# A change to a kernel

A Trainium2 kernel in raw Bass. Each change is traced through the code before it is run; then its result is given, and at the end why.

## The inputs

From the reference program:

~~~python
kernel_name = 'mk_cond_resid_d2_seqx_r2_6c9119'
~~~

The reference program's inputs, by name, type and shape:

~~~text
x: float32 [8, 1024, 512]
cond_1024: float32 [8, 512]
L0_cond_base_up: float32 [512, 512]
L0_cond_base_down: float32 [512, 512]
L0_cond_ln_gamma: float32 [512]
L0_cond_ln_beta: float32 [512]
L0_cond_W1: float32 [512, 512]
L0_cond_bias1: float32 [512]
L0_cond_W2: float32 [512, 16384]
L0_cond_bias2: float32 [16384]
L1_cond_Wx: float32 [512, 2048]
L1_cond_Wh: float32 [512, 2048]
L1_cond_b: float32 [2048]
~~~

## The kernel

This version passes the check below. Parts that the changes do not touch are left out, as marked.

~~~python
from contextlib import ExitStack
import concourse.bass as bass
from concourse import mybir
ALU = mybir.AluOpType
ACT = mybir.ActivationFunctionType
F32 = mybir.dt.float32
F16 = mybir.dt.float16
U32 = mybir.dt.uint32
AX_X = mybir.AxisListType.X
RMAX = bass.bass_isa.ReduceOp.max
P = 128
LN_EPS = 1e-5
H_SCALE = 2.0 ** 15
W_TOP = 2.0 ** 14
MAX_FLOOR = 2.0 ** -40
EXPONENT_BITS = 0x7F800000
def lowrank_mixer_then_lstm(nc, x, cond, base_up, base_down, ln_gamma, ln_beta, W1, bias1,
                            W2, bias2, Wx, Wh, b, out):
    NB, T, D = x.shape
    KC = D // P
    G = Wh.shape[1] // D
    R = W2.shape[1] // D // 4
    NG4 = G * D
    TB = 32
    NBLK = T // TB
    NCB = G * KC
    TOK = NB * TB
    TT = TOK // P
    BPT = NB // TT
    WCH = W2.shape[1] // 512
    DBL = 512 // R
    BR = NB * R
    assert (NB, KC, G, R, NCB, TT) == (8, 4, 4, 8, 16, 2) and D == 512
    adapt_dram = nc.dram_tensor("adapt_scratch", [WCH, NB, R, DBL], F32).ap()
    def lanes(w):
        return [w[P * q:P * (q + 1), :].rearrange("(B p) n -> p B n", p=32) for q in range(KC)]
    def in_lanes(ap):
        return ap.rearrange("a (q B p) -> a q B p", q=KC, B=KC)
    def lane_view(ap):
        return ap.rearrange("a (B q p) -> a q B p", q=KC, B=KC)
    with ExitStack() as ctx:
        def sb(name, shape, dt):
            return ctx.enter_context(nc.sbuf_tensor(name, shape, dt))
        def sem(name):
            return ctx.enter_context(nc.semaphore(name))
        banks = [ctx.enter_context(nc.psum_tensor(f"bank{i}", [P, 512], F32)) for i in range(8)]
        pace = {e: sem(f"pace_{e}") for e in ("sp", "pool", "dve")}
        ident = sb("ident", [P, P], F32)
        wh_hi = sb("wh_hi", [P, KC, NG4], F16)
        wh_lo = sb("wh_lo", [P, KC, NG4], F16)
        wx_l = sb("wx_l", [P, KC, NCB, P], F32)
        based = sb("based", [P, KC, D], F32)
        baseu = sb("baseu", [P, KC, D], F32)
        a2_c = sb("a2_c", [P, KC, BR], F32)
        b1_c = sb("b1_c", [P, KC, BR], F32)
        b2_t = sb("b2_t", [2 * BR, D], F32)
        a1_t = sb("a1_t", [2 * BR, D], F32)
        own = sb("own", [2 * BR, NB, TB], F32)
        bias_z = sb("bias_z", [P, NCB], F32)
        h0_z = sb("h0_z", [P, NCB, NB], F32)
        w_scale = sb("w_scale", [P, 1], F32)
        w_scale_h = sb("w_scale_h", [P, 1], F32)
        gate_scale = sb("gate_scale", [P, 1], F32)
        z_units = sb("z_units", [P, 1], F32)
        arena = sb("arena", [P, 24200], F32)
        at = [0]
        def take(parts, *dims):
            n = 1
            for d in dims:
                n *= d
            v = arena[0:parts, at[0]:at[0] + n]
            at[0] += n
            if len(dims) == 1:
                return v
            names = "abcd"[:len(dims)]
            return v.rearrange(f"z ({' '.join(names)}) -> z {' '.join(names)}", **dict(zip(names[1:], dims[1:])))
        wh32 = take(P, KC, NG4)
        wx32 = take(P, KC, NG4)
        bup = take(P, KC, D)
        w1_sb = take(P, KC, D)
        cond_sb = take(NB, D)
        cond_l = take(NB, D)
        gam = take(NB, D)
        bet = take(NB, D)
        cn = take(NB, D)
        cT = take(P, KC, NB)
        condT = take(P, KC, NB)
        b1_sb = take(P, KC)
        brow = take(NCB, P)
# ... lines 90 to 98 left out
        h0_t = take(P, 2, 8, 32)
        hidT = sb("hidT", [P, KC, NB], F32)
        ld_cond = sem("ld_cond")
        ld_small = sem("ld_small")
        ld_bias = sem("ld_bias")
        ld_w1 = sem("ld_w1")
        ld_wh = sem("ld_wh")
        ld_wx = sem("ld_wx")
        ld_bup = sem("ld_bup")
        ld_based = sem("ld_based")
        ident_zero = sem("ident_zero")
        ident_ok = sem("ident_ok")
        own_step = sem("own_step")
        ld_own = sem("ld_own")
        wx_ok = sem("wx_ok")
        ln_step = sem("ln_step")
        sdev_ok = sem("sdev_ok")
        cn_ok = sem("cn_ok")
        cT_ps = sem("cT_ps")
# ... lines 118 to 120 left out
        hid_ps = sem("hid_ps")
        hid_ok = sem("hid_ok")
        bup_ps = sem("bup_ps")
        bup_ok = sem("bup_ok")
        wmax_ok = sem("wmax_ok")
        wmax_all = sem("wmax_all")
        ws_step = sem("ws_step")
        whi_ok = sem("whi_ok")
        wlo_ok = sem("wlo_ok")
        bz_ok = sem("bz_ok")
        h0_zero = sem("h0_zero")
        h0_tr = sem("h0_tr")
        cond_l_ok = sem("cond_l_ok")
        h0_ps = sem("h0_ps")
        h0_ok = sem("h0_ok")
        with nc.Block() as block:
            @block.sync
            def _(sp):
                sp.dma_start(cond_sb, cond).then_inc(ld_cond, 16)
                sp.dma_start(gam, ln_gamma.partition_broadcast(NB)).then_inc(ld_small, 16)
                sp.dma_start(bet, ln_beta.partition_broadcast(NB)).then_inc(ld_small, 16)
                sp.dma_start(w1_sb, W1.rearrange("(c p) n -> p c n", p=P)).then_inc(ld_w1, 16)
                sp.dma_start(bup, base_up.rearrange("(c p) n -> p c n", p=P)).then_inc(ld_bup, 16)
                for q, rows in enumerate(lanes(Wh)):
                    sp.dma_start(wh32[32 * q:32 * q + 32], rows).then_inc(ld_wh, 16)
                for q, rows in enumerate(lanes(Wx)):
                    sp.dma_start(wx32[32 * q:32 * q + 32], rows).then_inc(ld_wx, 16)
                for q, rows in enumerate(lanes(base_down)):
                    sp.dma_start(based[32 * q:32 * q + 32], rows).then_inc(ld_based, 16)
                sp.wait_ge(ld_wx, 16 * KC)
                sp.wait_ge(ld_based, 16 * KC)
            @block.gpsimd
            def _(pool):
                nc.gpsimd.memset(ident[:], 0.0).then_inc(ident_zero, 1)
                pool.wait_ge(ident_zero, 1)
                nc.gpsimd.affine_select(out=ident[:], in_=ident[:], compare_op=ALU.not_equal, fill=1.0,
                                        base=0, pattern=[[-1, P]], channel_multiplier=1).then_inc(ident_ok, 1)
                nc.gpsimd.memset(own[0:BR], 1.0).then_inc(own_step, 1)
                pool.wait_ge(own_step, 1)
                nc.gpsimd.affine_select(out=own[0:BR], in_=own[0:BR], compare_op=ALU.is_ge, fill=0.0, base=0,
                                        pattern=[[-R, NB], [0, TB]], channel_multiplier=1).then_inc(own_step, 1)
                pool.wait_ge(own_step, 2)
                nc.gpsimd.affine_select(out=own[0:BR], in_=own[0:BR], compare_op=ALU.is_ge, fill=0.0, base=R - 1,
                                        pattern=[[R, NB], [0, TB]], channel_multiplier=-1).then_inc(own_step, 1)
                pool.wait_ge(own_step, 3)
                pool.dma_start(own[BR:2 * BR], own[0:BR]).then_inc(ld_own, 16)
                with nc.allow_non_contiguous_dma("512 bias values, once"):
                    pool.dma_start(b1_sb, bias1.rearrange("(c p) -> p c", p=P)).then_inc(ld_bias, 16)
                bv = b.rearrange("(g q h c p) -> h c g q p", g=G, q=KC, h=2, c=2)
                for h in range(2):
                    for c in range(2):
                        pool.dma_start(brow[8 * h + c:8 * h + c + 7:2, :].rearrange("g (q p) -> g q p", q=KC),
                                       bv[h, c]).then_inc(ld_bias, 16)
                pool.wait_ge(wmax_ok, 5)
                nc.gpsimd.partition_all_reduce(wexp, winv, P, RMAX).then_inc(wmax_all, 1)
                pool.wait_ge(ld_own, 16)
            @block.vector
            def _(dve):
                nc.vector.memset(banks[2][:], 0.0)
                nc.vector.memset(banks[3][:], 0.0).then_inc(h0_zero, 1)
                dve.wait_ge(ld_cond, 16)
                nc.vector.tensor_copy(lane_view(cond_l), in_lanes(cond_sb)).then_inc(cond_l_ok, 1)
                nc.vector.bn_stats(stats, cond_sb).then_inc(ln_step, 1)
                dve.wait_ge(ln_step, 1)
                nc.vector.bn_aggr(mv, stats).then_inc(ln_step, 1)
                dve.wait_ge(ln_step, 2)
                nc.vector.tensor_scalar(veps, mv[:, 1:2], LN_EPS, None, ALU.add).then_inc(ln_step, 1)
                dve.wait_ge(sdev_ok, 1)
                nc.vector.reciprocal(rstd, sdev).then_inc(ln_step, 1)
                dve.wait_ge(ln_step, 4)
                nc.vector.tensor_scalar(newt[:, 0:1], rstd, rstd, veps, ALU.mult, ALU.mult).then_inc(ln_step, 1)
                dve.wait_ge(ln_step, 5)
                nc.vector.tensor_scalar(newt[:, 1:2], newt[:, 0:1], -0.5, 1.5, ALU.mult, ALU.add).then_inc(ln_step, 1)
                dve.wait_ge(ln_step, 6)
                nc.vector.tensor_scalar(rstd, rstd, newt[:, 1:2], None, ALU.mult).then_inc(ln_step, 1)
                dve.wait_ge(ln_step, 7)
                nc.vector.tensor_scalar(cn, cond_sb, mv[:, 0:1], rstd, ALU.subtract, ALU.mult).then_inc(ln_step, 1)
                dve.wait_ge(ln_step, 8)
                dve.wait_ge(ld_small, 16 * 2)
                nc.vector.tensor_tensor(cn, cn, gam, ALU.mult).then_inc(ln_step, 1)
                dve.wait_ge(ln_step, 9)
                nc.vector.tensor_tensor(cn, cn, bet, ALU.add).then_inc(cn_ok, 1)
                dve.wait_ge(condT_ps, 1)
                nc.vector.tensor_copy(condT, banks[1][:, 0:KC * NB].rearrange("p (c n) -> p c n", c=KC)).then_inc(condT_ok, 1)
                dve.wait_ge(cT_ps, 1)
                nc.vector.tensor_copy(cT, banks[0][:, 0:KC * NB].rearrange("p (c n) -> p c n", c=KC)).then_inc(cT_ok, 1)
                for lc in range(KC):
                    dve.wait_ge(bup_ps, lc + 1)
                    nc.vector.tensor_scalar(lane_view(baseu[:, lc, :]), in_lanes(banks[4 + lc][:]), H_SCALE, None,
                                            ALU.mult).then_inc(bup_ok, 1)
                dve.wait_ge(ld_wh, 16 * KC)
                for kb in range(KC):
                    nc.vector.tensor_reduce(wmax[:, kb:kb + 1], wh32[:, kb, :], AX_X, ALU.max,
                                            apply_absolute_value=True).then_inc(wmax_ok, 1)
                dve.wait_ge(wmax_ok, 4)
                nc.vector.tensor_reduce(winv, wmax, AX_X, ALU.max).then_inc(wmax_ok, 1)
                dve.wait_ge(wmax_all, 1)
                nc.vector.tensor_scalar(wexp, wexp, MAX_FLOOR, None, ALU.max).then_inc(ws_step, 1)
                dve.wait_ge(ws_step, 1)
                nc.vector.tensor_scalar(wexp.bitcast(U32), wexp.bitcast(U32), EXPONENT_BITS, None,
# ... lines 221 to 223 left out
                dve.wait_ge(ws_step, 3)
                nc.vector.tensor_scalar(w_scale[:], winv, W_TOP, None, ALU.mult).then_inc(ws_step, 1)
                nc.vector.tensor_scalar(w_scale_h[:], winv, 0.5 * W_TOP, None, ALU.mult).then_inc(ws_step, 1)
                nc.vector.tensor_scalar(z_units[:], winv, W_TOP * H_SCALE, None, ALU.mult).then_inc(ws_step, 1)
                nc.vector.tensor_scalar(gate_scale[:], wexp, 1.0 / (W_TOP * H_SCALE), None, ALU.mult).then_inc(ws_step, 1)
                dve.wait_ge(ws_step, 7)
                for kb in range(KC):
                    for lo, hi, sc in ((0, 3 * D, w_scale_h), (3 * D, 4 * D, w_scale)):
                        nc.vector.tensor_scalar(wh_hi[:, kb, lo:hi], wh32[:, kb, lo:hi], sc[:, 0:1], None,
                                                ALU.mult).then_inc(whi_ok, 1)
                for kb in range(KC):
                    dve.wait_ge(whi_ok, 2 * kb + 2)
                    for lo, hi, sc in ((0, 3 * D, w_scale_h), (3 * D, 4 * D, w_scale)):
                        nc.vector.scalar_tensor_tensor(out=wh_lo[:, kb, lo:hi], in0=wh32[:, kb, lo:hi], scalar=sc[:, 0:1],
                                                       in1=wh_hi[:, kb, lo:hi], op0=ALU.mult,
                                                       op1=ALU.subtract).then_inc(wlo_ok, 1)
                nc.vector.tensor_scalar(bias_z[:], banks[1][:, 64:64 + NCB], z_units[:, 0:1], None,
                                        ALU.mult).then_inc(bz_ok, 1)
                dve.wait_ge(bz_ok, 1)
                for half in range(2):
                    nc.vector.tensor_scalar(bias_z[:, 8 * half:8 * half + 6], bias_z[:, 8 * half:8 * half + 6], 0.5, None,
                                            ALU.mult).then_inc(bz_ok, 1)
                dve.wait_ge(h0_ps, 1)
                for half in range(2):
                    nc.vector.transpose(h0_t[:, half].rearrange("p a b -> p (a b)"), banks[2 + half][:, 0:256]).then_inc(h0_tr, 1)
                dve.wait_ge(h0_tr, 2)
                for half in range(2):
                    nc.vector.tensor_scalar(h0_z[:, 8 * half:8 * half + 6, :], h0_t[:, half, 0:6, 0:NB], z_units[:, 0:1], 0.5,
                                            ALU.mult, ALU.mult).then_inc(h0_ok, 1)
                    nc.vector.tensor_scalar(h0_z[:, 8 * half + 6:8 * half + 8, :], h0_t[:, half, 6:8, 0:NB],
                                            z_units[:, 0:1], None, ALU.mult).then_inc(h0_ok, 1)
            @block.scalar
            def _(act):
                act.wait_ge(ln_step, 3)
                nc.scalar.activation(sdev, veps, ACT.Sqrt).then_inc(sdev_ok, 1)
                act.wait_ge(ld_bias, 16 * 5)
                for i in range(KC):
                    act.wait_ge(hid_ps, i + 1)
                    nc.scalar.activation(hidT[:, i, :], banks[0][:, 64 + i * NB:64 + (i + 1) * NB], ACT.Gelu,
                                         bias=b1_sb[:, i:i + 1]).then_inc(hid_ok, 1)
                act.wait_ge(ld_wx, 16 * KC)
                for kb in range(KC):
                    for g in range(G):
                        for half in range(2):
                            cb = 8 * half + 2 * g
                            src = wx32[:, kb, g * D:(g + 1) * D].rearrange("p (q h c l) -> p h c q l", q=KC, h=2, c=2)
                            nc.scalar.activation(wx_l[:, kb, cb:cb + 2, :].rearrange("p c (q l) -> p c q l", q=KC),
                                                 src[:, half], ACT.Copy, scale=0.5 if g < 3 else 1.0).then_inc(wx_ok, 1)
            @block.tensor
            def _(pe):
                pe.wait_ge(ident_ok, 1)
                pe.wait_ge(cond_l_ok, 1)
                for B in range(KC):
                    mm = nc.tensor.transpose(banks[1][:, B * NB:(B + 1) * NB], cond_l[:, B * P:(B + 1) * P], ident[0:NB, 0:NB])
                pe.wait_ge(ld_bias, 16 * 5)
                nc.tensor.transpose(banks[1][:, 64:64 + NCB], brow, ident[0:NCB, 0:NCB]).then_inc(condT_ps, 1)
                pe.wait_ge(ld_bup, 16)
                for lc in range(KC):
                    for kc in range(KC):
                        mm = nc.tensor.transpose(banks[4 + lc][:, kc * P:(kc + 1) * P], bup[:, kc, lc * P:(lc + 1) * P],
                                                 ident[:])
                    mm.then_inc(bup_ps, 1)
                pe.wait_ge(cn_ok, 1)
                for c in range(KC):
                    mm = nc.tensor.transpose(banks[0][:, c * NB:(c + 1) * NB], cn[:, c * P:(c + 1) * P], ident[0:NB, 0:NB])
                mm.then_inc(cT_ps, 1)
                pe.wait_ge(cT_ok, 1)
                pe.wait_ge(ld_w1, 16)
                for i in range(KC):
                    if i:
                        pe.wait_ge(hid_ok, i)
                    for c in range(KC):
                        mm = nc.tensor.matmul(banks[0][:, 64 + i * NB:64 + (i + 1) * NB], w1_sb[:, c, i * P:(i + 1) * P], cT[:, c, :],
                                              start=(c == 0), stop=(c == KC - 1))
                    mm.then_inc(hid_ps, 1)
                pe.wait_ge(condT_ok, 1)
                pe.wait_ge(ld_wh, 16 * KC)
                pe.wait_ge(h0_zero, 1)
                for half in range(2):
                    for kb in range(KC):
                        for q in range(KC):
                            mm = nc.tensor.matmul(
                                banks[2 + half][32 * q:32 * q + NB, 0:256], condT[:, kb, :],
                                wh32[:, kb, :].rearrange("p (g q c) -> p g q c", g=G, q=KC)[:, :, q, 64 * half:64 * half + 64],
                                start=(kb == 0), stop=(kb == KC - 1), tile_position=(0, 32 * q))
                mm.then_inc(h0_ps, 1)
        at[0] = 0
        NW = 4
        w2_sb = [take(P, KC, 512) for _ in range(NW)]
        b2_sb = [take(NB, 512) for _ in range(NW)]
        ad_sb = [take(NB, R, DBL) for _ in range(NW)]
        ld_w2 = [sem(f"ld_w2_{i}") for i in range(NW)]
        ad_ps = sem("ad_ps")
        ad_ok = sem("ad_ok")
        st_ad = [sem(f"st_ad_{i}") for i in range(NW)]
        w2_v = W2.rearrange("(c p) (w n) -> w p c n", p=P, n=512)
        bias2_v = bias2.rearrange("(w n) -> w n", n=512)
        with nc.Block() as block:
            @block.sync
            def _(sp):
                for i in range(NW):
                    sp.dma_start(w2_sb[i], w2_v[i]).then_inc(ld_w2[i], 16)
                    sp.dma_start(b2_sb[i], bias2_v[i].partition_broadcast(NB)).then_inc(ld_w2[i], 16)
                with sp.Fori(1, WCH // NW) as r:
                    for i in range(NW):
                        sp.wait_ge(ad_ok, (r - 1) * NW + (i + 1))
                        sp.sem_inc(pace["sp"], 1)
                        sp.dma_start(w2_sb[i], w2_v[bass.ds(r * NW + i, 1)].rearrange("a p c n -> p (a c) n")).then_inc(ld_w2[i], 16)
                        sp.dma_start(b2_sb[i], bias2_v[bass.ds(r * NW + i, 1), :].rearrange("a n -> (a n)").partition_broadcast(NB)
                                     ).then_inc(ld_w2[i], 16)
            @block.tensor
            def _(pe):
                def turn(r, first):
                    for i in range(NW):
                        pe.wait_ge(ld_w2[i], r * 32 + 32)
                        if i == 0 and not first:
                            pe.wait_ge(ad_ok, r * NW)
                        for c in range(KC):
                            mm = nc.tensor.matmul(banks[i][0:NB, :], hidT[:, c, :], w2_sb[i][:, c, :],
                                                  start=(c == 0), stop=(c == KC - 1))
                        mm.then_inc(ad_ps, 1)
                turn(0, True)
                with pe.Fori(1, WCH // NW) as r:
                    turn(r, False)
            @block.vector
            def _(dve):
                def turn(r, first):
                    for i in range(NW):
                        dve.wait_ge(ad_ps, r * NW + (i + 1))
                        if not first:
                            dve.wait_ge(st_ad[i], r * 16)
                        nc.vector.tensor_tensor(ad_sb[i].rearrange("b r d -> b d r"),
                                                banks[i][0:NB, :].rearrange("b (d r) -> b d r", r=R),
                                                b2_sb[i].rearrange("b (d r) -> b d r", r=R), ALU.add).then_inc(ad_ok, 1)
                turn(0, True)
                with dve.Fori(1, WCH // NW) as r:
                    turn(r, False)
            @block.scalar
            def _(act):
                with act.Fori(0, WCH // NW) as r:
                    for i in range(NW):
                        act.wait_ge(ad_ok, r * NW + (i + 1))
                        act.dma_start(adapt_dram[bass.ds(r * NW + i, 1)].rearrange("a b r d -> (a b) r d"),
                                      ad_sb[i]).then_inc(st_ad[i], 16)
                for i in range(NW):
                    act.wait_ge(st_ad[i], 16 * WCH // NW)
        at[0] = 0
        a2_t = take(BR, D)
        b1_t = take(BR, D)
        a1_raw = take(2 * BR, D)
        ld_nat = sem("ld_nat")
        ld_lane = sem("ld_lane")
        fac_ps = sem("fac_ps")
        fac_ok = sem("fac_ok")
        a1_ok = sem("a1_ok")
        with nc.Block() as block:
            @block.sync
            def _(sp):
                ad_v = adapt_dram.rearrange("(j q h) b r (c p) -> j h c (b r) q p", j=4, q=KC, c=2)
                for j, dst in ((1, b1_t), (3, b2_t[0:BR]), (3, b2_t[BR:2 * BR])):
                    sp.dma_start(dst.rearrange("r (w d) -> r w d", d=DBL),
                                 adapt_dram[8 * j:8 * j + 8].rearrange("w b r d -> (b r) w d")).then_inc(ld_nat, 16)
                for j, dst in ((2, a2_t), (0, a1_raw[0:BR]), (0, a1_raw[BR:2 * BR])):
                    for B in range(KC):
                        sp.dma_start(dst[:, B * P:(B + 1) * P].rearrange("r (q p) -> r q p", q=KC),
                                     ad_v[j, B // 2, B % 2]).then_inc(ld_lane, 16)
                sp.wait_ge(ld_nat, 16 * 3)
                sp.wait_ge(ld_lane, 16 * 3 * KC)
            @block.tensor
            def _(pe):
                pe.wait_ge(ld_nat, 16 * 3)
                pe.wait_ge(ld_lane, 16 * 3 * KC)
                for k in range(KC):
                    mm = nc.tensor.transpose(banks[0][:, k * BR:(k + 1) * BR], a2_t[:, k * P:(k + 1) * P], ident[0:BR, 0:BR])
                mm.then_inc(fac_ps, 1)
                for k in range(KC):
                    mm = nc.tensor.transpose(banks[1][:, k * BR:(k + 1) * BR], b1_t[:, k * P:(k + 1) * P], ident[0:BR, 0:BR])
                mm.then_inc(fac_ps, 1)
            @block.vector
            def _(dve):
                for i, dst in enumerate((a2_c, b1_c)):
                    dve.wait_ge(fac_ps, i + 1)
                    nc.vector.tensor_copy(dst[:], banks[i][:, 0:KC * BR].rearrange("p (k r) -> p k r", k=KC)).then_inc(fac_ok, 1)
                dve.wait_ge(ld_lane, 16 * 3 * KC)
                nc.vector.tensor_scalar(a1_t[:], a1_raw, H_SCALE, None, ALU.mult).then_inc(a1_ok, 1)
        at[0] = 0
        XS = 4
        xz = take(P, NCB, NB, 2 * TB)
        x2s = take(P, XS * KC, TOK)
        hs = take(P, KC, NB, 2 * TB)
        xn = take(P, TT, D)
        xl = take(P, TT, D)
        xT = take(P, KC, TOK)
        midT = take(P, KC, TOK)
# ... lines 418 to 432 left out
        def pair(name):
            return [sem(f"{name}0"), sem(f"{name}1")]
# ... lines 435 to 476 left out
        def mix_out(i):
            return mix_bank[i % 3]
        UM_AT, MID_AT, VM_AT, OUT_AT, MIX_END = 3, 4, 17, 18, 31
        TERMS = KC + 1
        def terms(base, s):
            return [i for i in range(TERMS * KC) if base + 2 * i // 3 == s]
        def last_step(base, k):
            return base + 2 * (TERMS * k + TERMS - 1) // 3
        with nc.Block() as block:
            @block.sync
            def _(sp):
                def load_x(m):
                    for bt in range(NB):
                        sp.dma_start(xn[TB * (bt % BPT):TB * (bt % BPT + 1), bt // BPT, :],
                                     x_v[bass.ds(m & (NBLK - 1), 1), bt].rearrange("m t d -> (m t) d")).then_inc(ld_xn, 16)
                def store_y(n, tt):
                    sp.wait_ge(y_ok, n * (TT * KC) + (tt * KC + KC + 1))
                    sp.sem_inc(pace["sp"], 1)
                    for i in range(BPT):
                        sp.dma_start(out_v[bass.ds((n + NBLK - 1) & (NBLK - 1), 1), tt * BPT + i].rearrange(
                            "m t d -> (m t) d"), y_n[tt][TB * i:TB * (i + 1), :]).then_inc(st_y, 16)
                    sp.wait_ge(st_y, n * (16 * NB) + 16 * BPT * (tt + 1))
                    sp.sem_inc(y_free[tt], 1)
                load_x(0)
                for m in range(1, 4):
                    sp.wait_ge(xl_ok, TT * m)
                    load_x(m)
                for tt in range(TT):
                    sp.sem_inc(y_free[tt], 1)
                with sp.Fori(0, NBLK) as n:
                    store_y(n, 0)
                    sp.wait_ge(xl_ok, n * TT + TT * 4)
                    sp.sem_inc(pace["sp"], 1)
                    load_x(n + 4)
                    store_y(n, 1)
                for tt in range(TT):
                    store_y(NBLK, tt)
                sp.wait_ge(ld_xn, 16 * NB * (NBLK + 4))
                sp.wait_ge(st_y, 16 * NB * (NBLK + 1))
            @block.gpsimd
            def _(pool):
                def x_lane(m, tt):
                    if tt == 0:
                        pool.wait_ge(ld_xn, m * (16 * NB) + 16 * NB)
                        if not isinstance(m, int) or m > 0:
                            pool.wait_ge(xT_ps, m * KC)
                        pool.sem_inc(pace["pool"], 1)
                    nc.gpsimd.tensor_copy(lane_view(xl[:, tt, :]), in_lanes(xn[:, tt, :])).then_inc(xl_ok, 1)
                def y_sum(n, k):
                    tt, B = k // KC, k % KC
                    if k == 0:
                        pool.wait_ge(hs_ok, n * TB + 2)
                    pool.wait_ge(y_ps, n * (TT * KC) + (k + 1))
                    nc.gpsimd.tensor_tensor(
                        y_t.rearrange("p (b t) -> p b t", t=TB),
                        hs_t[:, B * NB + tt * BPT:B * NB + (tt + 1) * BPT, bass.ds(((n + 1) & 1) * TB, TB)],
                        x2s_t[:, bass.ds(((n + 3) & (XS - 1)) * (KC * NB) + (B * NB + tt * BPT), BPT), :],
                        ALU.add).then_inc(y_add, 1)
                def keep_h(s, pos, t):
                    pool.wait_ge(h32_ok[0], t + 1)
                    pool.wait_ge(h32_ok[1], t + 1)
                    pool.sem_inc(pace["pool"], 1)
                    nc.gpsimd.tensor_copy(hs[:, :, :, bass.ds(pos, 1)].rearrange("p c b t -> p c (b t)"),
                                          hc[:, s & 1]).then_inc(hs_ok, 1)
                for m in range(3):
                    for tt in range(TT):
                        x_lane(m, tt)
                pool.wait_ge(state_ok, 7)
                pool.sem_inc(hs_ok, 2)
                with pool.Fori(0, NBLK) as n:
                    for s in range(TB):
                        if s % KC == 0:
                            y_sum(n, s // KC)
                        if s % KC == 2 and s // KC in (1, 3):
                            x_lane(n + 3, s // (2 * KC))
                        keep_h(s, (n & 1) * TB + s, n * TB + s)
                for k in range(TT * KC):
                    y_sum(NBLK, k)
            @block.tensor
            def _(pe):
                def mix(m, s):
                    if s < 2:
                        for B in (2 * s, 2 * s + 1):
# ... lines 560 to 566 left out
                            for tt in range(TT):
                                mm = nc.tensor.transpose(mix_out(B)[:, tt * P:(tt + 1) * P],
                                                         xl[:, tt, B * P:(B + 1) * P], ident[:])
                            mm.then_inc(xT_ps, 1)
                    if s == UM_AT:
                        pe.wait_ge(xT_ok, m * KC + KC)
                        for B in range(KC):
                            part = slice(BR * (B % 2), BR * (B % 2) + BR)
                            mm = nc.tensor.matmul(mix_out(4)[part, 0:TOK], a2_c[:, B, :], xT[:, B, :],
                                                  start=(B < 2), stop=(B >= 2), tile_position=(0, BR * (B % 2)))
                        mm.then_inc(um_ps, 1)
                    for i in terms(MID_AT, s):
                        lc, term = i // TERMS, i % TERMS
# ... lines 580 to 586 left out
                        else:
                            if lc == 0:
                                pe.wait_ge(um_ok, m + 1)
                            nc.tensor.matmul(mix_out(5 + lc)[:, 0:TOK], b2_t[:, lc * P:(lc + 1) * P],
                                             um.rearrange("p b t -> p (b t)"), start=False,
                                             stop=True).then_inc(mid_ps, 1)
                    if s == VM_AT:
                        pe.wait_ge(mid_ok, m * KC + KC)
                        for lc in range(KC):
                            part = slice(BR * (lc % 2), BR * (lc % 2) + BR)
                            mm = nc.tensor.matmul(mix_out(9)[part, 0:TOK], b1_c[:, lc, :], midT[:, lc, :],
                                                  start=(lc < 2), stop=(lc >= 2), tile_position=(0, BR * (lc % 2)))
                        mm.then_inc(vm_ps, 1)
                    for i in terms(OUT_AT, s):
                        B, term = i // TERMS, i % TERMS
# ... lines 602 to 608 left out
                        else:
                            if B == 0:
                                pe.wait_ge(vm_ok, m + 1)
                            nc.tensor.matmul(mix_out(10 + B)[:, 0:TOK], a1_t[:, B * P:(B + 1) * P],
                                             vm.rearrange("p b t -> p (b t)"), start=False,
                                             stop=True).then_inc(out_ps, 1)
                def project(m, s):
                    turn, kb = s // KC, s % KC
                    if kb == 0 and (turn > 0 or not isinstance(m, int) or m > 0):
                        pe.wait_ge(proj_ok, m * NCB + 2 * turn)
                    if s == 0:
                        pe.wait_ge(x2_ok, m * KC + KC)
# ... lines 621 to 627 left out
                def turn_y(n, k):
                    pe.wait_ge(y_add, n * (TT * KC) + (k + 1))
                    pe.wait_ge(y_ok, n * (TT * KC) + (k + 1))
                    nc.tensor.transpose(y_bank[:, 0:P], y_t, ident[:]).then_inc(y_ps, 1)
                def recur(parity, n_half, chunks, start=False, stop=False):
                    for kb in chunks:
                        for part in range(2):
                            for q in range(KC):
                                mm = nc.tensor.matmul(
                                    z_bank[n_half][32 * q:32 * q + 2 * NB, 0:256], h_st[:, parity, kb, :],
                                    wh_v[part][:, kb, :, q, 64 * n_half:64 * n_half + 64],
                                    start=(start and kb == chunks[0] and part == 0),
                                    stop=(stop and kb == chunks[-1] and part == 1), tile_position=(0, 32 * q))
                    return mm
# ... lines 642 to 671 left out
                def mix(m, s):
                    for B in (2 * s, 2 * s + 1) if s < 2 else ():
                        act.wait_ge(xT_ps, m * KC + (B + 1))
                        nc.scalar.activation(xT[:, B, :], mix_out(B)[:, 0:TOK], ACT.Copy).then_inc(xT_ok, 1)
                    for lc in range(KC):
                        if s == last_step(MID_AT, lc):
                            act.wait_ge(mid_ps, m * KC + (lc + 1))
                            nc.scalar.activation(midT[:, lc, :], mix_out(5 + lc)[:, 0:TOK], ACT.Gelu).then_inc(mid_ok, 1)
                def take_projection(m, turn):
                    for i in range(2):
                        cb = 2 * turn + i
                        act.wait_ge(proj_ps, m * NCB + (cb + 1))
                        nc.scalar.activation(xz[:, cb, :, bass.ds((m & 1) * TB, TB)],
                                             proj_bank[i][:, 0:TOK].rearrange("p (b t) -> p b t", t=TB), ACT.Identity,
                                             bias=bias_z[:, cb:cb + 1], scale=proj_s).then_inc(proj_ok, 1)
                def xz_step(pos):
                    nc.scalar.activation(xc[:], xz[:, :, :, bass.ds(pos, 1)].rearrange("p a b t -> p a (b t)"),
                                         ACT.Copy).then_inc(xc_ok, 1)
                def take_y(n, k):
                    tt, B = k // KC, k % KC
                    act.wait_ge(y_ps, n * (TT * KC) + (k + 2))
                    if B == 0:
                        act.wait_ge(y_free[tt], n + 1)
                    nc.scalar.activation(y_n[tt].rearrange("a (q B p) -> a B q p", q=KC, B=KC)[:, B],
                                         y_bank[:, 0:P].rearrange("a (q p) -> a q p", q=KC), ACT.Copy,
                                         scale=1.0 / H_SCALE).then_inc(y_ok, 1)
# ... lines 698 to 745 left out
                def to_lanes(half, t):
                    dve.wait_ge(z_ps[half], t + 1)
                    nc.vector.transpose(zt[half][:].rearrange("p a b -> p (a b)"),
                                        z_bank[half][:, 0:256]).then_inc(zt_ok[half], 1)
                def add_projection(half, t):
                    dve.wait_ge(zt_ok[half], t + 1)
                    nc.vector.tensor_tensor(u[half][:], zt[half][:, :, 0:NB],
                                            xc[:, 8 * half:8 * half + 8, :], ALU.add).then_inc(u_ok[half], 1)
                def add_low(half, t):
                    dve.wait_ge(u_ok[half], t + 1)
                    nc.vector.tensor_tensor(z[half][:], zt[half][:, :, NB:2 * NB], u[half][:],
                                            ALU.add).then_inc(z_ok[half], 1)
                def cell_parts(half, t):
                    dve.wait_ge(gt_ok[half], t + 1)
                    nc.vector.scalar_tensor_tensor(out=parts[half][:], in0=gt[half][:, 0:4, :], scalar=1.0,
                                                   in1=gt[half][:, 6:10, :], op0=ALU.add,
                                                   op1=ALU.mult).then_inc(parts_ok[half], 1)
                def new_cell(half, t):
                    dve.wait_ge(parts_ok[half], t + 1)
                    nc.vector.scalar_tensor_tensor(out=cell2[half], in0=parts[half][:, 2:4, :], scalar=0.5,
                                                   in1=parts[half][:, 0:2, :], op0=ALU.mult,
                                                   op1=ALU.add).then_inc(cell_ok[half], 1)
                def new_h(half, par, t):
                    ch = slice(2 * half, 2 * half + 2)
                    dve.wait_ge(tc_ok[half], t + 1)
                    nc.vector.tensor_tensor(h_st[:, 1 - par, ch, 0:NB], os_[half][:], tc[half][:], ALU.mult)
                    nc.vector.tensor_tensor(hc[:, par, ch, :], os_[half][:], tc[half][:],
                                            ALU.mult).then_inc(h32_ok[half], 1)
                def h_rest(half, par, t):
                    ch = slice(2 * half, 2 * half + 2)
                    dve.wait_ge(h32_ok[half], t + 1)
                    nc.vector.tensor_tensor(h_st[:, 1 - par, ch, NB:2 * NB], hc[:, par, ch, :],
                                            h_st[:, 1 - par, ch, 0:NB], ALU.subtract).then_inc(h_ok[half], 1)
# ... lines 779 to 814 left out
_INS = ['x', 'cond_1024', 'L0_cond_base_up', 'L0_cond_base_down', 'L0_cond_ln_gamma', 'L0_cond_ln_beta',
        'L0_cond_W1', 'L0_cond_bias1', 'L0_cond_W2', 'L0_cond_bias2', 'L1_cond_Wx', 'L1_cond_Wh', 'L1_cond_b']
_OUTS = [((8, 1024, 512), 'float32')]
def kernel(**inputs):
# ... lines 819 to 824 left out
    for name in _INS:
        a = _np.ascontiguousarray(inputs[name])
        arrays[f"in_{name}_dram"] = a
        args.append(nc.dram_tensor(f"in_{name}_dram", a.shape, _mybir.dt.from_np(a.dtype), kind="ExternalInput").ap())
    for i, (shape, dtype) in enumerate(_OUTS):
        dt = _mybir.dt.from_np(_np.dtype(dtype))
        args.append(nc.dram_tensor(f"out_{i}_dram", shape, dt, kind="ExternalOutput").ap())
# ... lines 832 to 836 left out
~~~

## The check

Each version is built for the chip and then run in the instruction-level simulator with its race detector on. The run must end, and the outputs must be finite and agree with the reference within bounds. A version can fail by a data race, a semaphore race, a deadlock, NaN or inf, wrong values, a read of memory that it has not written, or a refusal by the build. The simulator fills memory that was never written with NaN and refuses most reads of bytes that still belong to an earlier tile.

## Change 1, to the kernel above

~~~diff
--- before.py
+++ after.py
@@ -27,11 +27,9 @@
     TOK = NB * TB
     TT = TOK // P
     BPT = NB // TT
-    WCH = W2.shape[1] // 512
-    DBL = 512 // R
+    WT = 4 * KC
     BR = NB * R
     assert (NB, KC, G, R, NCB, TT) == (8, 4, 4, 8, 16, 2) and D == 512
-    adapt_dram = nc.dram_tensor("adapt_scratch", [WCH, NB, R, DBL], F32).ap()
     def lanes(w):
         return [w[P * q:P * (q + 1), :].rearrange("(B p) n -> p B n", p=32) for q in range(KC)]
     def in_lanes(ap):
@@ -62,7 +60,7 @@
         w_scale_h = sb("w_scale_h", [P, 1], F32)
         gate_scale = sb("gate_scale", [P, 1], F32)
         z_units = sb("z_units", [P, 1], F32)
-        arena = sb("arena", [P, 24200], F32)
+        arena = sb("arena", [P, 27400], F32)
         at = [0]
         def take(parts, *dims):
             n = 1
@@ -75,9 +73,16 @@
             names = "abcd"[:len(dims)]
             return v.rearrange(f"z ({' '.join(names)}) -> z {' '.join(names)}", **dict(zip(names[1:], dims[1:])))
         wh32 = take(P, KC, NG4)
-        wx32 = take(P, KC, NG4)
-        bup = take(P, KC, D)
-        w1_sb = take(P, KC, D)
+        wx32 = wh32
+        NW = 3
+        w2_sb = [take(P, KC, P * R) for _ in range(NW)]
+        bup, w1_sb = (w2_sb[2][:, 2 * i:2 * i + 2, :].rearrange("p a (b n) -> p (a b) n", b=2) for i in range(2))
+        fac = take(P, WT, BR)
+        bias_u = take(P, WT, R)
+        a2_n = take(P, KC, BR)
+        a1_n = take(P, KC, 2, BR)
+        b2_n = take(P, KC, 2, BR)
+        a2_t = take(BR, D)
         cond_sb = take(NB, D)
         cond_l = take(NB, D)
         gam = take(NB, D)
@@ -105,6 +110,13 @@
         ld_wh = sem("ld_wh")
         ld_wx = sem("ld_wx")
         ld_bup = sem("ld_bup")
+        ld_bias2 = sem("ld_bias2")
+        ld_w2 = [sem(f"ld_w2_{i}") for i in range(NW)]
+        ad_ps = sem("ad_ps")
+        ad_ok = sem("ad_ok")
+        fac_ok = sem("fac_ok")
+        fac_ps = sem("fac_ps")
+        lane_ok = sem("lane_ok")
         ld_based = sem("ld_based")
         ident_zero = sem("ident_zero")
         ident_ok = sem("ident_ok")
@@ -133,6 +145,7 @@
         cond_l_ok = sem("cond_l_ok")
         h0_ps = sem("h0_ps")
         h0_ok = sem("h0_ok")
+        w2_v = W2.rearrange("(c p) (w n) -> w p c n", p=P, n=P * R)
         with nc.Block() as block:
             @block.sync
             def _(sp):
@@ -143,11 +156,21 @@
                 sp.dma_start(bup, base_up.rearrange("(c p) n -> p c n", p=P)).then_inc(ld_bup, 16)
                 for q, rows in enumerate(lanes(Wh)):
                     sp.dma_start(wh32[32 * q:32 * q + 32], rows).then_inc(ld_wh, 16)
-                for q, rows in enumerate(lanes(Wx)):
-                    sp.dma_start(wx32[32 * q:32 * q + 32], rows).then_inc(ld_wx, 16)
+                for i in range(2):
+                    sp.dma_start(w2_sb[i], w2_v[i]).then_inc(ld_w2[i], 16)
+                sp.wait_ge(hid_ps, KC)
+                sp.wait_ge(bup_ps, KC)
+                sp.dma_start(w2_sb[2], w2_v[2]).then_inc(ld_w2[2], 16)
                 for q, rows in enumerate(lanes(base_down)):
                     sp.dma_start(based[32 * q:32 * q + 32], rows).then_inc(ld_based, 16)
-                sp.wait_ge(ld_wx, 16 * KC)
+                with sp.Fori(1, WT // NW) as r:
+                    for i in range(NW):
+                        sp.wait_ge(ad_ps, r * NW + (i + 1 - NW))
+                        sp.sem_inc(pace["sp"], 1)
+                        sp.dma_start(w2_sb[i], w2_v[bass.ds(r * NW + i, 1)].rearrange("a p c n -> p (a c) n")
+                                     ).then_inc(ld_w2[i], 16)
+                sp.wait_ge(ad_ps, WT - NW)
+                sp.dma_start(w2_sb[0], w2_v[WT - 1]).then_inc(ld_w2[0], 16)
                 sp.wait_ge(ld_based, 16 * KC)
             @block.gpsimd
             def _(pool):
@@ -171,9 +194,16 @@
                     for c in range(2):
                         pool.dma_start(brow[8 * h + c:8 * h + c + 7:2, :].rearrange("g (q p) -> g q p", q=KC),
                                        bv[h, c]).then_inc(ld_bias, 16)
+                pool.dma_start(bias_u, bias2.rearrange("(w p r) -> p w r", p=P, r=R)).then_inc(ld_bias2, 16)
                 pool.wait_ge(wmax_ok, 5)
                 nc.gpsimd.partition_all_reduce(wexp, winv, P, RMAX).then_inc(wmax_all, 1)
                 pool.wait_ge(ld_own, 16)
+                pool.wait_ge(wlo_ok, 2 * KC)
+                pool.wait_ge(h0_ps, 1)
+                for q, rows in enumerate(lanes(Wx)):
+                    pool.dma_start(wx32[32 * q:32 * q + 32], rows).then_inc(ld_wx, 16)
+                pool.wait_ge(ld_wx, 16 * KC)
+                pool.wait_ge(ld_bias2, 16)
             @block.vector
             def _(dve):
                 nc.vector.memset(banks[2][:], 0.0)
@@ -252,6 +282,35 @@
                                             ALU.mult, ALU.mult).then_inc(h0_ok, 1)
                     nc.vector.tensor_scalar(h0_z[:, 8 * half + 6:8 * half + 8, :], h0_t[:, half, 6:8, 0:NB],
                                             z_units[:, 0:1], None, ALU.mult).then_inc(h0_ok, 1)
+                dve.wait_ge(ld_wx, 16 * KC)
+                for kb in range(KC):
+                    for g in range(G):
+                        for half in range(2):
+                            cb = 8 * half + 2 * g
+                            src = wx32[:, kb, g * D:(g + 1) * D].rearrange("p (q h c l) -> p h c q l", q=KC, h=2, c=2)
+                            nc.vector.tensor_scalar(wx_l[:, kb, cb:cb + 2, :].rearrange("p c (q l) -> p c q l", q=KC),
+                                                    src[:, half], 0.5 if g < 3 else 1.0, None, ALU.mult).then_inc(wx_ok, 1)
+                def add_bias(j, dst):
+                    dve.wait_ge(ad_ok, KC * (j + 1))
+                    nc.vector.tensor_tensor(dst.rearrange("p q (b r) -> p q b r", r=R),
+                                            fac[:, KC * j:KC * (j + 1), :].rearrange("p q (b r) -> p q b r", r=R),
+                                            bias_u[:, KC * j:KC * (j + 1), :].unsqueeze(2).to_broadcast([P, KC, NB, R]),
+                                            ALU.add).then_inc(fac_ok, 1)
+                dve.wait_ge(ld_bias2, 16)
+                for i in range(2):
+                    add_bias(0, a1_n[:, :, i, :])
+                add_bias(1, b1_c[:])
+                add_bias(2, a2_n)
+                for i in range(2):
+                    add_bias(3, b2_n[:, :, i, :])
+                dve.wait_ge(fac_ps, 1)
+                nc.vector.tensor_scalar(lane_view(a1_t[:]), in_lanes(banks[3][:]), H_SCALE, None, ALU.mult)
+                dve.wait_ge(fac_ps, 2)
+                nc.vector.tensor_copy(lane_view(a2_t), in_lanes(banks[0][0:BR, :])).then_inc(lane_ok, 1)
+                dve.wait_ge(fac_ps, 3)
+                nc.vector.tensor_copy(b2_t[:], banks[2][:])
+                dve.wait_ge(fac_ps, 4)
+                nc.vector.tensor_copy(a2_c[:], banks[1][:, 0:KC * BR].rearrange("p (k r) -> p k r", k=KC)).then_inc(lane_ok, 1)
             @block.scalar
             def _(act):
                 act.wait_ge(ln_step, 3)
@@ -261,14 +320,14 @@
                     act.wait_ge(hid_ps, i + 1)
                     nc.scalar.activation(hidT[:, i, :], banks[0][:, 64 + i * NB:64 + (i + 1) * NB], ACT.Gelu,
                                          bias=b1_sb[:, i:i + 1]).then_inc(hid_ok, 1)
-                act.wait_ge(ld_wx, 16 * KC)
-                for kb in range(KC):
-                    for g in range(G):
-                        for half in range(2):
-                            cb = 8 * half + 2 * g
-                            src = wx32[:, kb, g * D:(g + 1) * D].rearrange("p (q h c l) -> p h c q l", q=KC, h=2, c=2)
-                            nc.scalar.activation(wx_l[:, kb, cb:cb + 2, :].rearrange("p c (q l) -> p c q l", q=KC),
-                                                 src[:, half], ACT.Copy, scale=0.5 if g < 3 else 1.0).then_inc(wx_ok, 1)
+                def take_tile(w, i):
+                    act.wait_ge(ad_ps, w + 1)
+                    nc.scalar.activation(fac[:, bass.ds(w, 1), :].rearrange("p a n -> p (a n)"), banks[4 + i][:, 0:BR],
+                                         ACT.Copy).then_inc(ad_ok, 1)
+                with act.Fori(0, WT // NW) as r:
+                    for i in range(NW):
+                        take_tile(r * NW + i, i)
+                take_tile(WT - 1, 0)
             @block.tensor
             def _(pe):
                 pe.wait_ge(ident_ok, 1)
@@ -307,105 +366,43 @@
                                 wh32[:, kb, :].rearrange("p (g q c) -> p g q c", g=G, q=KC)[:, :, q, 64 * half:64 * half + 64],
                                 start=(kb == 0), stop=(kb == KC - 1), tile_position=(0, 32 * q))
                 mm.then_inc(h0_ps, 1)
-        at[0] = 0
-        NW = 4
-        w2_sb = [take(P, KC, 512) for _ in range(NW)]
-        b2_sb = [take(NB, 512) for _ in range(NW)]
-        ad_sb = [take(NB, R, DBL) for _ in range(NW)]
-        ld_w2 = [sem(f"ld_w2_{i}") for i in range(NW)]
-        ad_ps = sem("ad_ps")
-        ad_ok = sem("ad_ok")
-        st_ad = [sem(f"st_ad_{i}") for i in range(NW)]
-        w2_v = W2.rearrange("(c p) (w n) -> w p c n", p=P, n=512)
-        bias2_v = bias2.rearrange("(w n) -> w n", n=512)
-        with nc.Block() as block:
-            @block.sync
-            def _(sp):
+                def tile(w, turn, i):
+                    pe.wait_ge(ld_w2[i], turn * 16 + 16)
+                    if isinstance(turn, int) and turn == 0:
+                        pe.wait_ge(bup_ok, i + 1)
+                    else:
+                        pe.wait_ge(ad_ok, w + (1 - NW))
+                    for r in range(R):
+                        for c in range(KC):
+                            mm = nc.tensor.matmul(banks[4 + i][:, 0:BR].rearrange("p (b r) -> p b r", r=R)[:, :, r],
+                                                  w2_sb[i][:, c, :].rearrange("p (u r) -> p u r", r=R)[:, :, r],
+                                                  hidT[:, c, :], start=(c == 0), stop=(c == KC - 1))
+                    mm.then_inc(ad_ps, 1)
+                pe.wait_ge(hid_ok, KC)
                 for i in range(NW):
-                    sp.dma_start(w2_sb[i], w2_v[i]).then_inc(ld_w2[i], 16)
-                    sp.dma_start(b2_sb[i], bias2_v[i].partition_broadcast(NB)).then_inc(ld_w2[i], 16)
-                with sp.Fori(1, WCH // NW) as r:
+                    tile(i, 0, i)
+                with pe.Fori(1, WT // NW) as turn:
                     for i in range(NW):
-                        sp.wait_ge(ad_ok, (r - 1) * NW + (i + 1))
-                        sp.sem_inc(pace["sp"], 1)
-                        sp.dma_start(w2_sb[i], w2_v[bass.ds(r * NW + i, 1)].rearrange("a p c n -> p (a c) n")).then_inc(ld_w2[i], 16)
-                        sp.dma_start(b2_sb[i], bias2_v[bass.ds(r * NW + i, 1), :].rearrange("a n -> (a n)").partition_broadcast(NB)
-                                     ).then_inc(ld_w2[i], 16)
-            @block.tensor
-            def _(pe):
-                def turn(r, first):
-                    for i in range(NW):
-                        pe.wait_ge(ld_w2[i], r * 32 + 32)
-                        if i == 0 and not first:
-                            pe.wait_ge(ad_ok, r * NW)
-                        for c in range(KC):
-                            mm = nc.tensor.matmul(banks[i][0:NB, :], hidT[:, c, :], w2_sb[i][:, c, :],
-                                                  start=(c == 0), stop=(c == KC - 1))
-                        mm.then_inc(ad_ps, 1)
-                turn(0, True)
-                with pe.Fori(1, WCH // NW) as r:
-                    turn(r, False)
-            @block.vector
-            def _(dve):
-                def turn(r, first):
-                    for i in range(NW):
-                        dve.wait_ge(ad_ps, r * NW + (i + 1))
-                        if not first:
-                            dve.wait_ge(st_ad[i], r * 16)
-                        nc.vector.tensor_tensor(ad_sb[i].rearrange("b r d -> b d r"),
-                                                banks[i][0:NB, :].rearrange("b (d r) -> b d r", r=R),
-                                                b2_sb[i].rearrange("b (d r) -> b d r", r=R), ALU.add).then_inc(ad_ok, 1)
-                turn(0, True)
-                with dve.Fori(1, WCH // NW) as r:
-                    turn(r, False)
-            @block.scalar
-            def _(act):
-                with act.Fori(0, WCH // NW) as r:
-                    for i in range(NW):
-                        act.wait_ge(ad_ok, r * NW + (i + 1))
-                        act.dma_start(adapt_dram[bass.ds(r * NW + i, 1)].rearrange("a b r d -> (a b) r d"),
-                                      ad_sb[i]).then_inc(st_ad[i], 16)
-                for i in range(NW):
-                    act.wait_ge(st_ad[i], 16 * WCH // NW)
-        at[0] = 0
-        a2_t = take(BR, D)
-        b1_t = take(BR, D)
-        a1_raw = take(2 * BR, D)
-        ld_nat = sem("ld_nat")
-        ld_lane = sem("ld_lane")
-        fac_ps = sem("fac_ps")
-        fac_ok = sem("fac_ok")
-        a1_ok = sem("a1_ok")
-        with nc.Block() as block:
-            @block.sync
-            def _(sp):
-                ad_v = adapt_dram.rearrange("(j q h) b r (c p) -> j h c (b r) q p", j=4, q=KC, c=2)
-                for j, dst in ((1, b1_t), (3, b2_t[0:BR]), (3, b2_t[BR:2 * BR])):
-                    sp.dma_start(dst.rearrange("r (w d) -> r w d", d=DBL),
-                                 adapt_dram[8 * j:8 * j + 8].rearrange("w b r d -> (b r) w d")).then_inc(ld_nat, 16)
-                for j, dst in ((2, a2_t), (0, a1_raw[0:BR]), (0, a1_raw[BR:2 * BR])):
-                    for B in range(KC):
-                        sp.dma_start(dst[:, B * P:(B + 1) * P].rearrange("r (q p) -> r q p", q=KC),
-                                     ad_v[j, B // 2, B % 2]).then_inc(ld_lane, 16)
-                sp.wait_ge(ld_nat, 16 * 3)
-                sp.wait_ge(ld_lane, 16 * 3 * KC)
-            @block.tensor
-            def _(pe):
-                pe.wait_ge(ld_nat, 16 * 3)
-                pe.wait_ge(ld_lane, 16 * 3 * KC)
+                        tile(turn * NW + i, turn, i)
+                tile(WT - 1, WT // NW, 0)
+                pe.wait_ge(bz_ok, 1)
+                pe.wait_ge(h0_tr, 2)
+                pe.wait_ge(fac_ok, 2)
                 for k in range(KC):
-                    mm = nc.tensor.transpose(banks[0][:, k * BR:(k + 1) * BR], a2_t[:, k * P:(k + 1) * P], ident[0:BR, 0:BR])
+                    mm = nc.tensor.transpose(banks[3][:, k * P:(k + 1) * P], a1_n[:, k].rearrange("p a b -> p (a b)"), ident[:])
                 mm.then_inc(fac_ps, 1)
+                pe.wait_ge(fac_ok, 4)
                 for k in range(KC):
-                    mm = nc.tensor.transpose(banks[1][:, k * BR:(k + 1) * BR], b1_t[:, k * P:(k + 1) * P], ident[0:BR, 0:BR])
+                    mm = nc.tensor.transpose(banks[0][0:BR, k * P:(k + 1) * P], a2_n[:, k], ident[:])
                 mm.then_inc(fac_ps, 1)
-            @block.vector
-            def _(dve):
-                for i, dst in enumerate((a2_c, b1_c)):
-                    dve.wait_ge(fac_ps, i + 1)
-                    nc.vector.tensor_copy(dst[:], banks[i][:, 0:KC * BR].rearrange("p (k r) -> p k r", k=KC)).then_inc(fac_ok, 1)
-                dve.wait_ge(ld_lane, 16 * 3 * KC)
-                nc.vector.tensor_scalar(a1_t[:], a1_raw, H_SCALE, None, ALU.mult).then_inc(a1_ok, 1)
+                pe.wait_ge(fac_ok, 6)
+                for k in range(KC):
+                    mm = nc.tensor.transpose(banks[2][:, k * P:(k + 1) * P], b2_n[:, k].rearrange("p a b -> p (a b)"), ident[:])
+                mm.then_inc(fac_ps, 1)
+                pe.wait_ge(lane_ok, 1)
+                for k in range(KC):
+                    mm = nc.tensor.transpose(banks[1][:, k * BR:(k + 1) * BR], a2_t[:, k * P:(k + 1) * P], ident[0:BR, 0:BR])
+                mm.then_inc(fac_ps, 1)
         at[0] = 0
         XS = 4
         xz = take(P, NCB, NB, 2 * TB)
~~~

### Trace

1. Hunks in order.
- Constants: `WCH`, `DBL` and `adapt_dram` go; `WT = 16`.
- Arena grows from 24200 to 27400 floats.
- `wx32 = wh32`. Three `w2_sb` slots are added, with `bup`/`w1_sb` as views of slot 2, plus `fac`, `bias_u`, `a2_n`, `a1_n`, `b2_n`, `a2_t`.
- Semaphores: `ld_bias2`, `ld_w2[0..2]`, `ad_ps`, `ad_ok`, `fac_ok`, `fac_ps`, `lane_ok`. `w2_v` is cut into 16 tiles of 1024 columns.
- sync: W2 loads, waits on `hid_ps`/`bup_ps`, a loop over `ad_ps`. gpsimd: the `bias_u` load, then the Wx load.
- vector: `wx_l` scaling, `add_bias`, four copies from PSUM. scalar: `take_tile` from banks 4..6.
- tensor: `tile`, then transposes into banks 3, 0, 2, 1. Two later blocks are removed.

2. Does the arena hold the takes? In floats: 8192 + 3·4096 = 20480; fac 1024, bias_u 128, a2_n 256, a1_n 512, b2_n 512, a2_t 512 give 23424. Five [8,512] takes give 25984; cT, condT, b1_sb and brow give 26180; h0_t gives 26692. Lines 90 to 98 are left out, but the old printed sum was 23748 of 24200, so they take at most 452. The total is at most 27144, below 27400.

3. Does SBUF hold it? The named tensors are wh_hi/lo 32768, wx_l 32768, based/baseu 16384, a2_c/b1_c 2048, b2_t/a1_t 4096, own 1024, ident 512, and small ones about 720 bytes. With arena 109600 this is about 199920 bytes of roughly 212992. The later `sb` tensors are in left-out lines. From their uses (`zt` 2048, `xc` 512, `h_st`, `hc`, `u`, `z`, `gt`, `parts`, `os_`, `tc`) they come to some 5 to 6 KB against 13 KB of room. `y_n`, `um` and `vm` are used without `[:]`, the way arena takes are. It likely fits, though the total cannot be fully formed.

4. Slot 2 aliasing: can W2 tile 2 overwrite `bup` or `w1_sb` too early? `bup` is rows 0:2 of slot 2 viewed as [P,4,512], and `w1_sb` is rows 2:4. Only PE reads them. Sync has `sp.wait_ge(hid_ps, KC)` and `sp.wait_ge(bup_ps, KC)` before the load. `bup_ps` reaches 4 after the last transpose and `hid_ps` reaches 4 after the last W1 matmul. Ordered.

5. `wx32 = wh32`: readers of Wh are the reductions, `wh_hi`, `wh_lo` and the h0 matmuls. Pool waits `wlo_ok` 8 (2 per kb, 4 kb) and `h0_ps` 1. The 8th `wlo_ok` comes from the last DVE reader, and DVE is strict FIFO. `h0_ps` comes from the last h0 matmul, and matmuls complete in order. Then four loads raise `ld_wx` to 64, and DVE waits 64 before reading. The old scalar-engine reader of `wx32` is removed, so its wait goes with it.

6. W2 loop on sync: r = 1..4, i = 0..2, tiles 3..14. At r=1, i=0 it waits `ad_ps` ≥ 1, so tile 0 is consumed. At r=3, i=1 it loads tile 10 into slot 1 after `ad_ps` ≥ 8, so tile 7 is consumed. At r=4, i=2 it waits 12, so tile 11 is consumed. The last load (tile 15, slot 0) waits 13, so tile 12 is consumed. `ld_w2[0]` gets 16 for tile 0, 80 after tile 12, 96 after tile 15. PE's `tile(WT - 1, 5, 0)` waits 5·16+16 = 96. Can two loads in flight share a semaphore? PE's wait on the earlier full count precedes the `ad_ps` that releases the later load, so no wait is met by mixed increments.

7. PSUM banks 4..6: tiles 0, 1, 2 wait `bup_ok` 1, 2, 3, which is DVE's read of banks 4, 5, 6. Tile 3 waits `ad_ok` ≥ 1, tile 10 waits 8 (tile 7 read), tile 15 waits 13 (tile 12 read). Scalar's loop handles w = 0..14 with `ad_ps` ≥ w+1 and then w = 15 from bank 4. PE and ACT are never together in one bank.

8. Accumulation in `tile`: for each r, start at c=0 clears the written bits of the bank. The Trainium skill's PSUM page says that bits and not data are cleared, over the whole 2 KiB bank. Do the clears at r=1..7 harm earlier columns? Group r finishes its four matmuls before r+1 opens, so nothing later accumulates into column r. The output `[:, :, r]` is 8 columns at step 8; eight values of r fill 0:64, all of what scalar reads. Contraction is `w2[k,u] · hid[k,b]`, giving [u, b].

9. Index mapping. The old column was (w·64+d)·8+r with 8 chunks per factor; the new one is w·1024+u·8+r with 4 tiles per factor. Both give feature index·8+r, so j·KC is right. `fac` columns are (b r), as the old rows were. `bias_u` is `"(w p r) -> p w r"`, broadcast over b by `unsqueeze(2)`. Factors: 0 is a1, 1 is b1, 2 is a2, 3 is b2, as before.

10. Lane order: the old `ad_v` had d = q·128+h·64+c·32+p written at B·128+q·32+p, with B = 2h+c. New `lane_view(dst)` from `in_lanes(src)` maps (q B p) to (B q p), the same. It is applied to a1_t and a2_t, while b1_c and b2_t stay natural. The duplicate halves of a1_n and b2_n land on partitions 0:64 and 64:128 after the transpose. `H_SCALE` is still applied to a1.

11. Reuse of banks 0..3. Bank 3 is written after `h0_tr` ≥ 2 and `fac_ok` ≥ 2. Bank 0's earlier readers are closed by `cT_ok` and `hid_ok` ≥ 4. Bank 2 is closed by `h0_tr` ≥ 2. Bank 1 had readers condT (`condT_ok`) and bias_z (`bz_ok` ≥ 1, whose first increment is exactly that read). The last transposes read `a2_t` after `lane_ok` 1; the second `lane_ok` needs `fac_ps` 4, so it cannot meet that wait early.

12. Counts: `fac_ok` is a1 1–2, b1 3, a2 4, b2 5–6. PE waits 2, 4, 6. `ad_ok` waits are 4, 8, 12, 16, and the total is 16. DVE waits `fac_ps` 1..4 in PE's issue order (banks 3, 0, 2, 1), matching its reads.

13. Deadlock? Sync blocks on `hid_ps` only after issuing cond, W1, up, Wh and tiles 0, 1. PE reaches hid through DVE layer norm, pool's bias loads and ACT Gelu, none of which needs a later sync load. PE's tiles depend on sync, ACT and `bup_ok`. DVE's wait on `ld_wx` depends on its own earlier `wlo_ok` and on `h0_ps`, issued before PE's tiles. PE waits on `fac_ok` only after all tiles. No cycle is formed.

14. Legality: the `add_bias` operands have three free dimensions, the bias one with step 0 on b, and the DVE page of the Trainium skill names three 3-D patterns for the tensor_tensor layout. Both inputs start at partition 0. The DVE scaling of `wx_l` also has three free dimensions. The pool load of bias2 has runs of 8 contiguous floats, 2048 runs. It lies outside `allow_non_contiguous_dma`, but its last dimension is unit step. Pool touches no PSUM.

15. Uncovered completions: the a1_t and b2_t copies carry no increment. Their readers are in the next block, and so are the arena takes at offset 0. Every DMA into the arena is waited on by some engine before the block closes (`ld_w2` by PE, `ld_wx` and `ld_bias2` by pool).

16. Weighing: no fault follows from the printed lines. The riskiest access is Wx landing on Wh, closed by `pool.wait_ge(wlo_ok, 2 * KC)` and `pool.wait_ge(h0_ps, 1)`. Next is W2 tile 2 over `w1_sb`, closed by `sp.wait_ge(hid_ps, KC)`. Remaining doubt lies in the hidden `sb` sizes and in builder checks on the broadcast and short-run DMA. The forecast is a pass.

Verdict before the run: it passes the check (chance of passing: 86 in 100).

### Result

The version passed the check.

## Why change 1 passed

A near version failed with a data race:

~~~text
RaceCondition: Single-core race (core 0)
WRITE(arena) without proper synchronization with prior op WRITE(arena) that updates ld_bias2 to 16, but this WRITE only waited on ld_bias2 >= 0. Both are SDMA packets (numbered per (queue, engine) ring, over the whole run, in the order their producers registered them): prior is packets on SWDGE queue 0 (qPoolDynamic) engines 0,1,2,3,4,5,6,7,8,9,10,11,12,13,14,15 (#4 on engine 0); current is packets on SWDGE queue 0 (qPoolDynamic) engines 0,1,2,3,4,5,6,7,8,9,10,11,12,13,14,15 (#7 on engine 0): same ring (engine 0), but no packet from #4 up to (not including) #7 carries DMB or WB, and a bit on t [cut]
[cut]
~~~

From that version to this one:

~~~diff
--- before.py
+++ after.py
@@ -195,5 +195,5 @@
                         pool.dma_start(brow[8 * h + c:8 * h + c + 7:2, :].rearrange("g (q p) -> g q p", q=KC),
                                        bv[h, c]).then_inc(ld_bias, 16)
-                    pool.dma_start(bias_u, bias2.rearrange("(w p r) -> p w r", p=P, r=R)).then_inc(ld_bias2, 16)
+                pool.dma_start(bias_u, bias2.rearrange("(w p r) -> p w r", p=P, r=R)).then_inc(ld_bias2, 16)
                 pool.wait_ge(wmax_ok, 5)
                 nc.gpsimd.partition_all_reduce(wexp, winv, P, RMAX).then_inc(wmax_all, 1)
~~~

The change gives `bias_u` one writer and one completion count. `pool.dma_start(bias_u, ...)` stands after the `for h in range(2)` loop, so it is issued once. `ld_bias2` ends at 16, and both `dve.wait_ge(ld_bias2, 16)` and `pool.wait_ge(ld_bias2, 16)` mean that this load has landed.

In the near version the line is indented into the `h` loop and issued twice. The message names two WRITEs to `arena`, the prior one updating `ld_bias2` to 16 and the current one having waited only on `ld_bias2 >= 0`. Two loads write the same bytes with no wait between them. Its packets #4 and #7 on engine 0 likely fit: between the two `bias_u` loads lie the two `brow` loads of `h = 1`.

The deciding rule is in the message and on the Trainium skill's DMA page: a shared ring does not order two DMA writes; a completion wait does. That page also warns that two DMAs in flight on one semaphore can mix their increments. The near version's waits for 16, against a final 32, could then pass early.

The other large reuse, Wx over Wh, is held by `pool.wait_ge(wlo_ok, 2 * KC)` and `pool.wait_ge(h0_ps, 1)`.

On a chip. No chip run of this version is shown, and a pass in the simulator leaves that open.

The trace in hindsight. The forecast was right. Steps 4 to 7 and 11 decided it, closing the reuse of slots and banks; their counts recompute (`ad_ps` 1, 8, 12, 13; `ld_w2[0]` 96; `ad_ok` 1, 8, 13). Steps 14 and 15 reached the `bias_u` load and its wait, but neither noted that it sits outside the `h` loop and so runs once, the point on which the near version fails. Step 2 bounded the left-out lines 90 to 98 soundly at 452 floats. Step 3 rested partly on left-out tensors and a guess of 5 to 6 KB. The pass settles for the checker the doubts about space, the broadcast operand and the short-run load.

To carry over. When a change adds a DMA beside a loop, check by indentation how many times it is issued, and that its destination has one write in flight and its semaphore's final count equals what the waits ask for.
